# A change to a kernel

A Trainium2 kernel in raw Bass. Each change is traced through the code before it is run; then its result is given, and at the end why.

## The inputs

From the reference program:

~~~python
kernel_name = 'mk_adj_ffn_d1_adj_r2_d27da9'
~~~

The reference program's inputs, by name, type and shape:

~~~text
x: float32 [64, 128, 256]
adj: int32 [128, 128]
L0_gnn_W: float32 [256, 128]
L0_gnn_a: float32 [2, 128, 1]
L0_ffn_gate_w: float32 [16, 256]
L0_ffn_expert_bias: float32 [16]
L0_ffn_shared_gate_up: float32 [512, 256]
L0_ffn_shared_down: float32 [256, 256]
L0_ffn_expert_gate_up: float32 [16, 512, 256]
L0_ffn_expert_down: float32 [16, 256, 256]
~~~

## The kernel

This version passes the check below. Parts that the changes do not touch are left out, as marked.

~~~python
from contextlib import ExitStack
import concourse.bass as bass
from concourse import mybir
ALU = mybir.AluOpType
ACT = mybir.ActivationFunctionType
AX_X = mybir.AxisListType.X
F32 = mybir.dt.float32
F32R = mybir.dt.float32r
BF16 = mybir.dt.bfloat16
I32 = mybir.dt.int32
U32 = mybir.dt.uint32
P = 128
TILES = 64
TOKENS = TILES * P
D = 256
KD = D // P
O = 128
FF = 256
KF = FF // P
E = 16
TOP = 3
EPS = 1e-5
SLOPE = 0.2
NEG = -1e9
GS = 4
GROUPS = TILES // GS
REGION = TOKENS + P
TAG, GATE = D, D + E
ROW = D + 2 * E
LIST_ROWS = E * REGION + P
NO_ROW = 4 * TOKENS * TOP
SLOTS = (TOKENS * TOP + E * (P - 1)) // P
SLOTS += -SLOTS % 4
WIDE = 2 * FF
WX = KD * WIDE + KF * D
RING = 4
C_ID, C_LOW = 0, P
C_IOTA = 2 * P
C_BASE = C_IOTA + E
C_TAG = C_BASE + E
C_TILE = C_TAG + GS
C_PAD = C_TILE + 2
C_ONE = C_PAD + ROW
C_MOVE = C_ONE + E
C_ALL = C_MOVE + E
GROUP_SCATTERS = GS * TOP
# ... lines 47 to 61 left out
def build(nc, x, adj, w, wt, at, gate_wt, bias, weights, consts, out):
    with ExitStack() as ctx:
        def sb(name, shape, dt):
            return ctx.enter_context(nc.sbuf_tensor(name, shape, dt))
        def sem(name):
            return ctx.enter_context(nc.semaphore(name))
        def wait(eng, s, value):
            if isinstance(value, Group):
                value = value + 0
            if not (isinstance(value, int) and value <= 0):
                eng.wait_ge(s, value)
        def wait_alone(eng, s, value):
            value = value if isinstance(value, int) else eng.to_reg(value)
            eng.wait_ge(s_const, 16 * CONSTS)
            eng.wait_ge(s, value)
        lists = nc.dram_tensor("lists", [LIST_ROWS, ROW], F32).ap()
        split_w = nc.dram_tensor("split_w", [E, P, 2, WX], F32).ap()
        routed = nc.dram_tensor("routed", [TOKENS * TOP, D], F32).ap()
# ... lines 80 to 111 left out
        psums = sb("psums", [P, GS], F32)
# ... lines 113 to 130 left out
        before = sb("before", [P, 2, E], BF16)
# ... lines 132 to 156 left out
        bank = [ctx.enter_context(nc.psum_tensor(f"bank{i}", [P, 512], F32)) for i in range(8)]
# ... lines 158 to 183 left out
        s_tp = sem("prob_transposed")
        s_pT = sem("probT_ready")
        s_out = sem("attended")
# ... lines 187 to 189 left out
        s_x2T = sem("x2T_ready")
        s_lg = sem("logits")
        s_ez = sem("exp_logits")
        s_rt = [sem(f"route_step{i}") for i in range(13)]
        s_rk = sem("ranks")
        s_pos = [sem(f"position_step{i}") for i in range(4)]
        s_scat = [sem(f"scattered{i}") for i in range(2)]
# ... lines 197 to 220 left out
        CONSTS = 7
        xg = x.rearrange("(g j) p d -> g p j d", j=GS)
        class Group:
            def __init__(self, eng, twice, k, sums):
                self.eng, self.twice, self.k, self.sums = eng, twice, k, sums
            def at(self, k):
                return Group(self.eng, self.twice, self.k + k, self.sums)
            def __add__(self, k):
                if self.k + k not in self.sums:
                    self.sums[self.k + k] = self.eng.snap(self.twice + (self.k + k), min_val=0, max_val=GROUPS + 8)
                return self.sums[self.k + k]
            def __sub__(self, k):
                return self + -k
            def __rmul__(self, times):
                return times * self.twice + times * self.k
        def later(n, k):
            return n + k if isinstance(n, int) else n.at(k)
        def each_group(eng, body):
            for n in range(-4, 2):
                body(n, n % 2, n // 2)
            with eng.Fori(1, (GROUPS - 4) // 2) as i:
                sums = {}
                body(Group(eng, 2 * i, 0, sums), 0, i)
                body(Group(eng, 2 * i, 1, sums), 1, i)
            for n in range(GROUPS - 4, GROUPS):
                body(n, n % 2, n // 2)
        def ahead(n, p, r, lag):
            if isinstance(n, int) and not 0 <= n + lag < GROUPS:
                return None
            return later(n, lag), (p + lag) % 2, r + (p + lag) // 2
        def stages(eng, *parts):
            def step(n, p, r):
                for lag, part in parts:
                    g = ahead(n, p, r, lag)
                    if g is not None:
                        part(*g)
            each_group(eng, step)
        DRAIN = 3
# ... lines 259 to 272 left out
        def kind(j, in_b, lag):
            if not isinstance(j, int):
                return "list" if in_b else "shared"
            return "list" if 0 <= j + lag < SLOTS else "shared" if SLOTS <= j + lag < SLOTS + TILES else None
        block = ctx.enter_context(nc.Block())
        @block.sync
        def _(sp):
# ... lines 280 to 282 left out
            def load_x(c, p, r):
                wait(sp, s_x[p], 16 * r)
                sp.dma_start(X1[:, bass.ds(4 * c, 4), :], xg[bass.ds(c, 1)].squeeze(0)).then_inc(s_x[p], 16)
            def load_weights(m):
                wait(sp, s_wlo, m)
                sp.dma_start(wst[:], weights[bass.ds(m + 0, 1)].squeeze(0)).then_inc(s_win, 16)
            def store_weights(e, p, r):
                sp.wait_ge(s_whi, e + 2)
                sp.wait_ge(s_wlo, e + 2)
                sp.dma_start(split_w[bass.ds(e + 0, 1)].squeeze(0), ring[:, p].bitcast(F32)).then_inc(s_wout[p], 16)
# ... lines 293 to 298 left out
            def expert_weights(n, p, r):
                load_weights(later(n, 1))
                store_weights(n, p, r)
            stages(sp, (0, expert_weights))
            sp.wait_ge(s_rows, 1)
            pad = cs[:, C_PAD:C_PAD + ROW]
# ... lines 305 to 318 left out
            def load_tile(j, u):
                sp.reg_load(first_row, table[0:1, 1, bass.ds(j, 1)])
                row = sp.snap(first_row, min_val=0, max_val=E * REGION)
                wait(sp, s_tx, j - 3)
                wait(sp, s_dest, j - 3)
                sp.dma_start(xs[u][:], lists[bass.ds(row, P), :]).then_inc(s_xl[u], 16)
            def next_expert(j):
                first = sp.value_load(table[0:1, 2, bass.ds(j, 1)], min_val=0, max_val=1)
                with sp.If(first == 1):
                    e = sp.value_load(table[0:1, 0, bass.ds(j, 1)], min_val=0, max_val=E - RING)
                    sp.wait_ge(s_dn, j)
                    sp.wait_ge(s_w, 16 * (e + RING - 1))
                    sp.dma_start(ring[:, bass.ds((e + RING - 1) % RING, 1)].squeeze(1).bitcast(F32),
                                 split_w[bass.ds(e + RING - 1, 1)].squeeze(0)).then_inc(s_w, 16)
                with sp.Else():
                    pass
# ... lines 335 to 361 left out
        def _(pool):
            def scatter(a, p, r):
                wait_alone(pool, s_pos[3], a + 1)
                for j in range(GS):
                    for k in range(TOP):
                        i = TOP * j + k
                        nc.gpsimd.indirect_dma_start(
                            out=lists, out_offset=bass.IndirectOffsetOnAxis(ap=pos[p][:, i:i + 1], axis=0),
                            in_=x2[p][:, j, :], in_offset=None).then_inc(s_scat[p], 16)
            stages(pool, (0, scatter))
            def take_dest(j, u, r):
                wait_alone(pool, s_xl[u], 16 * r + 16)
                wait(pool, s_ys[u], 16 * r)
                e = pool.value_load(table[0:1, 0, bass.ds(j, 1)], min_val=0, max_val=E - 1)
                nc.gpsimd.tensor_copy(dest[u][:], xs[u][:, bass.ds(e + TAG, 1)])
                nc.gpsimd.tensor_copy(gate_j[u][:], xs[u][:, bass.ds(e + GATE, 1)]).then_inc(s_dest, 1)
            def scatter_y(j, u):
                wait_alone(pool, s_y, j + 1)
                pool.wait_ge(s_dest, j + 1)
                nc.gpsimd.indirect_dma_start(
                    out=routed, out_offset=bass.IndirectOffsetOnAxis(ap=dest[u][:, 0:1], axis=0),
                    in_=ysb[u][:], in_offset=None, bounds_check=TOKENS * TOP - 1,
                    oob_is_err=False).then_inc(s_ys[u], 16)
            def add_routed(t, u, r0):
                pool.wait_ge(s_yl[u], 16 * r0 + 16)
                for k in range(1, TOP):
                    if k > 1:
                        pool.wait_ge(s_acc, (TOP - 1) * t + k - 1)
                    nc.gpsimd.tensor_tensor(yr[:, u, 0:D], yr[:, u, 0:D], yr[:, u, k * D:(k + 1) * D],
                                            ALU.add).then_inc(s_acc, 1)
            pool.wait_ge(s_rows, 1)
            def step_b(j, u, r, in_b):
                if kind(j, in_b, -3) == "list":
                    scatter_y(j - 3, (u - 3) % 4)
                if kind(j, in_b, 0) == "list":
                    take_dest(j, u, r)
                if kind(j, in_b, -3) == "shared":
                    add_routed(j - 3 - SLOTS, (u - 3) % 4, r + (u - 3) // 4 - SLOTS // 4)
            each_tile(pool, step_b)
        @block.scalar
        def _(act):
            nc.scalar.preload_act_table_set("natural_log_exp_and_others")
            act.wait_ge(s_const, 16 * CONSTS)
            def split_high(m, p, r):
                act.wait_ge(s_win, 16 * m + 16)
                if isinstance(m, int) and m == 0:
                    nc.scalar.activation(shared[:, 0], wst[:], ACT.Copy).then_inc(s_whi, 1)
                    return
                wait(act, s_wout[p], 16 * r)
                nc.scalar.activation(ring[:, p, 0], wst[:], ACT.Copy).then_inc(s_whi, 1)
            def guess(steps, variance, nw, g):
                act.wait_ge(variance, g + 1)
                nc.scalar.activation(nw[:, 1], nw[:, 0], ACT.Ln).then_inc(steps[0], 1)
                act.wait_ge(steps[0], g + 1)
                nc.scalar.activation(nw[:, 2], nw[:, 1], ACT.Exp, scale=-0.5).then_inc(steps[1], 1)
            def guess1(g, p, r):
                guess(s_ex1, s_ln1[2], nw1, g)
            def guess2(b, p, r):
                guess(s_ex2, s_x1[4], nw2, b)
            def exp_logits(a, p, r):
                act.wait_ge(s_lg, a + 1)
                wait(act, s_rt[0], a)
                nc.scalar.activation(ez[:].rearrange("p j e -> p (j e)"), p_lg, ACT.Exp, scale=-1.0).then_inc(s_ez, 1)
            def slope(b, p, r):
                act.wait_ge(s_nb, b + 1)
                nc.scalar.activation(att[:].rearrange("p j n -> p (j n)"), p_n[:], ACT.Copy, scale=SLOPE).then_inc(s_slope, 1)
            def exp_scores(b, p, r):
                act.wait_ge(s_att[2], b + 1)
                wait(act, s_tp, b)
                for j in range(GS):
                    last = nc.scalar.activation(prob[:, j], att[:, j], ACT.Exp, bias=nmax[:, j:j + 1],
                                                accum_out=psums[:, j:j + 1])
                last.then_inc(s_exp, 1)
            def norm1(c, p, r):
                act.wait_ge(s_ln1[6], c + 1)
                wait(act, s_t1, c - 1)
                for j in range(GS):
                    last = nc.scalar.activation(xn1[:, p, j], X1[:, bass.ds(4 * c + j, 1)].squeeze(1), ACT.Identity,
                                                bias=ln1[:, p, j, 1:2], scale=ln1[:, p, j, 0:1])
                last.then_inc(s_xn1, 1)
            def copy_probT(b, p, r):
                act.wait_ge(s_tp, b + 1)
                wait(act, s_out, b)
                nc.scalar.activation(probT[:].rearrange("p j e -> p (j e)"), p_pt[:], ACT.Copy).then_inc(s_pT, 1)
            def copy_xnT(c, p, r):
                act.wait_ge(s_t1, c + 1)
                wait(act, s_h, c)
                nc.scalar.activation(xnT[:, 0], p_t[0][:], ACT.Copy)
                nc.scalar.activation(xnT[:, 1], p_t[1][:], ACT.Copy).then_inc(s_xnT, 1)
            def copy_h(c, p, r):
                act.wait_ge(s_h, c + 1)
                wait(act, s_out, c - 1)
                wait(act, s_x1[1], c - 1)
                for i in range(2):
                    last = nc.scalar.activation(hsb[:, p, 2 * i:2 * i + 2],
                                                p_h[i][:, 0:2 * (O + 2)].rearrange("p (j n) -> p j n", j=2), ACT.Copy)
                last.then_inc(s_hsb, 1)
            def norm2(b, p, r):
                act.wait_ge(s_x1[8], b + 1)
                wait(act, s_scat[p], 16 * GROUP_SCATTERS * r)
                for j in range(GS):
                    t = 4 * b + j
                    last = nc.scalar.activation(x2[p][:, j, 0:D], X1[:, bass.ds(t, 1)].squeeze(1), ACT.Identity,
                                                bias=ln2[:, bass.ds(t, 1), 1], scale=ln2[:, bass.ds(t, 1), 0])
                last.then_inc(s_x2, 1)
            def copy_x2T(b, p, r):
                act.wait_ge(s_t2, b + 1)
                wait(act, s_lg, b)
                nc.scalar.activation(x2T[:, 0], p_t[0][:], ACT.Copy)
                nc.scalar.activation(x2T[:, 1], p_t[1][:], ACT.Copy).then_inc(s_x2T, 1)
            def split_next(n, p, r):
                split_high(later(n, 1), p, r)
            split_high(0, 0, 0)
            stages(act, (3, norm1), (0, split_next), (3, copy_xnT), (2, exp_scores), (1, guess2), (3, copy_h),
                   (2, copy_probT), (1, norm2), (3, slope), (4, guess1), (1, copy_x2T), (1, exp_logits))
            act.wait_ge(s_rows, 1)
            for e in range(1, E, 2):
                c = act.value_load(counts_i[0:1, e:e + 1], min_val=0, max_val=TOKENS)
                act.dma_start(lists[bass.ds(c + e * REGION, P), :], cs[:, C_PAD:C_PAD + ROW]).then_inc(s_pad[1], 16)
            def tile_high(j, u):
                act.wait_ge(s_tx, j + 1)
                nc.scalar.activation(xTh[:, u % 2].rearrange("p k t -> p (k t)"), p_xT[u % 2][:, 0:D],
                                     ACT.Copy).then_inc(s_xh, 1)
            def hidden_high(j, u):
                act.wait_ge(s_th, j + 1)
                nc.scalar.activation(hTh[:, u % 2].rearrange("p k t -> p (k t)"), p_hT[u % 2][:, 0:FF],
                                     ACT.Copy).then_inc(s_hh, 1)
            def silu(j, u):
                act.wait_ge(s_gu, j + 1)
                nc.scalar.activation(gate[:, u % 2], p_gu[u % 2][:, 0:FF], ACT.Silu).then_inc(s_sg, 1)
            def result(j, u, r):
                act.wait_ge(s_dn, j + 1)
                wait(act, s_ys[u], 16 * r)
                act.wait_ge(s_dest, j + 1)
                nc.scalar.activation(ysb[u][:], p_y[u % 2][:, 0:D], ACT.Copy, scale=gate_j[u][:, 0:1]).then_inc(s_y, 1)
            def norm_shared(j, u):
                t = j - SLOTS
                wait(act, s_tx, j - 3)
                if isinstance(j, int) and j < SLOTS + 4:
                    act.wait_ge(s_dest, j - 3)
                nc.scalar.activation(xs[u][:, 0:D], X1[:, bass.ds(t, 1)].squeeze(1), ACT.Identity,
                                     bias=ln2[:, bass.ds(t, 1), 1], scale=ln2[:, bass.ds(t, 1), 0]).then_inc(s_xsh, 1)
            tile_high(0, 0)
            tile_high(1, 1)
            def step_b(j, u, r, in_b):
                if kind(j, in_b, -3) == "list":
                    result(j - 3, (u - 3) % 4, r + (u - 3) // 4)
                if kind(j, in_b, -1):
                    hidden_high(j - 1, (u - 1) % 4)
                if kind(j, in_b, 3) == "shared":
                    norm_shared(j + 3, (u + 3) % 4)
                if kind(j, in_b, 0):
                    silu(j, u)
                if kind(j, in_b, 2):
                    tile_high(j + 2, (u + 2) % 4)
            each_tile(act, step_b)
        @block.vector
        def _(dve):
            dve.wait_ge(s_const, 16 * CONSTS)
            nc.vector.tensor_copy(low_ones[:, 0:P], cs[:, C_LOW:C_LOW + P])
            nc.vector.memset(low_ones[:, P:2 * P], 1.0)
            nc.vector.memset(before[:, 0], 0.0)
            nc.vector.tensor_copy(tagbase[:], cs[:, C_TAG:C_TAG + GS])
            nc.vector.tensor_scalar(mask[:], adj_i[:], -1.0, 1.0, ALU.mult, ALU.add).then_inc(s_prep, 1)
            dve.wait_ge(s_prep, 1)
            nc.vector.tensor_scalar(mask[:], mask[:], NEG, None, ALU.mult).then_inc(s_prep, 1)
            dve.wait_ge(s_wa, 1)
            nc.vector.tensor_copy(wext[:, :, O:O + 2],
                                  p_h[0][:, 0:2 * KD].rearrange("p (k c) -> p k c", k=KD)).then_inc(s_prep, 1)
            def split_low(m, p):
                dve.wait_ge(s_whi, m + 1)
                first = isinstance(m, int) and m == 0
                dst = shared if first else ring[:, p]
                nc.vector.tensor_tensor(dst[:, 1], wst[:], dst[:, 0].bitcast(F32), ALU.subtract).then_inc(s_wlo, 1)
            def attention0(b, p, r):
                dve.wait_ge(s_slope, b + 1)
                nc.vector.tensor_tensor(att[:], att[:], p_n[:].rearrange("p (j n) -> p j n", j=GS),
                                        ALU.max).then_inc(s_att[0], 1)
            def attention1(b, p, r):
                dve.wait_ge(s_att[0], b + 1)
                nc.vector.tensor_tensor(att[:], att[:], mask[:].unsqueeze(1).to_broadcast([P, GS, P]),
                                        ALU.add).then_inc(s_att[1], 1)
            def attention2(b, p, r):
                dve.wait_ge(s_att[1], b + 1)
                nc.vector.tensor_reduce(nmax[:], att[:], AX_X, ALU.max, negate=True).then_inc(s_att[2], 1)
            def stats1_0(c, p, r):
                wait_alone(dve, s_x[p], 16 * r + 16)
                for j in range(GS):
                    last = nc.vector.bn_stats(st[:, j], X1[:, bass.ds(4 * c + j, 1)].squeeze(1))
                last.then_inc(s_ln1[0], 1)
            def stats1_1(c, p, r):
                wait_alone(dve, s_ln1[0], c + 1)
                for j in range(GS):
                    last = nc.vector.bn_aggr(mv[:, j], st[:, j])
                last.then_inc(s_ln1[1], 1)
            def stats1_2(c, p, r):
                dve.wait_ge(s_ln1[1], c + 1)
                nc.vector.tensor_scalar(nw1[:, 0], mv[:, :, 1], EPS, None, ALU.add).then_inc(s_ln1[2], 1)
            def newton(k, g, steps, first, nw, mean, scale, shift):
                if k > 0:
                    dve.wait_ge(steps[first + k - 1], g + 1)
                if k == 0:
                    ins = nc.vector.scalar_tensor_tensor(nw[:, 3], nw[:, 0], -0.5, nw[:, 2], ALU.mult, ALU.mult)
                elif k == 1:
                    ins = nc.vector.tensor_tensor(nw[:, 4], nw[:, 3], nw[:, 2], ALU.mult)
                elif k == 2:
                    ins = nc.vector.scalar_tensor_tensor(scale, nw[:, 4], 1.5, nw[:, 2], ALU.add, ALU.mult)
                else:
                    ins = nc.vector.scalar_tensor_tensor(shift, mean, -1.0, scale, ALU.mult, ALU.mult)
                ins.then_inc(steps[first + k], 1)
            def newton1(k):
                def part(c, p, r):
                    if k == 0:
                        dve.wait_ge(s_ex1[1], c + 1)
                        wait(dve, s_xn1, c - 1)
                    newton(k, c, s_ln1, 3, nw1, mv[:, :, 0], ln1[:, p, :, 0], ln1[:, p, :, 1])
                return part
            def newton2(k):
                def part(b, p, r):
                    if k == 0:
                        dve.wait_ge(s_ex2[1], b + 1)
                    newton(k, b, s_x1, 5, nw2, mv2[:, :, 0], ln2[:, bass.ds(4 * b, GS), 0], ln2[:, bass.ds(4 * b, GS), 1])
                return part
            def add_graph0(b, p, r):
                dve.wait_ge(s_out, b + 1)
                nc.vector.reciprocal(rsum[:], psums[:]).then_inc(s_x1[0], 1)
            def add_graph1(b, p, r):
                dve.wait_ge(s_x1[0], b + 1)
                for j in range(GS):
                    xt = X1[:, bass.ds(4 * b + j, 1), 0:O].squeeze(1)
                    nc.vector.scalar_tensor_tensor(xt, p_o[:, j * O:(j + 1) * O], rsum[:, j:j + 1], xt,
                                                   ALU.mult, ALU.add)
                xh = X1[:, bass.ds(4 * b, GS), O:D]
                nc.vector.tensor_tensor(xh, xh, hsb[:, p, :, 0:O], ALU.add).then_inc(s_x1[1], 1)
            def add_graph2(b, p, r):
                wait_alone(dve, s_x1[1], b + 1)
                for j in range(GS):
                    last = nc.vector.bn_stats(st2[:, j], X1[:, bass.ds(4 * b + j, 1)].squeeze(1))
                last.then_inc(s_x1[2], 1)
            def add_graph3(b, p, r):
                wait_alone(dve, s_x1[2], b + 1)
                for j in range(GS):
                    last = nc.vector.bn_aggr(mv2[:, j], st2[:, j])
                last.then_inc(s_x1[3], 1)
            def add_graph4(b, p, r):
                dve.wait_ge(s_x1[3], b + 1)
                nc.vector.tensor_scalar(nw2[:, 0], mv2[:, :, 1], EPS, None, ALU.add).then_inc(s_x1[4], 1)
            def route0(a, p, r):
                dve.wait_ge(s_ez, a + 1)
                nc.vector.tensor_scalar(aff1[:], ez[:], 1.0, None, ALU.add).then_inc(s_rt[0], 1)
            def route1(a, p, r):
                dve.wait_ge(s_rt[0], a + 1)
                nc.vector.reciprocal(aff[:], aff1[:]).then_inc(s_rt[1], 1)
            def route2(a, p, r):
                dve.wait_ge(s_rt[1], a + 1)
                nc.vector.tensor_tensor(score[:], aff[:], bias_s[:].unsqueeze(1).to_broadcast([P, GS, E]),
                                        ALU.add).then_inc(s_rt[2], 1)
            def route3(a, p, r):
                wait_alone(dve, s_rt[2], a + 1)
                for j in range(GS):
                    last = nc.vector.max(top8[:, j], score[:, j])
                last.then_inc(s_rt[3], 1)
            def route4(a, p, r):
                wait_alone(dve, s_rt[3], a + 1)
                for j in range(GS):
                    last = nc.vector.max_index(topi[:, j], top8[:, j], score[:, j])
                last.then_inc(s_rt[4], 1)
            def route5(a, p, r):
                dve.wait_ge(s_rt[4], a + 1)
                nc.vector.tensor_copy(topf[:], topi[:, :, 0:TOP]).then_inc(s_rt[5], 1)
            def route6(a, p, r):
                dve.wait_ge(s_rt[5], a + 1)
                iota = cs[:, C_IOTA:C_IOTA + E].unsqueeze(1).to_broadcast([P, TOP, E])
                for j in range(GS):
                    last = nc.vector.tensor_tensor(onehot[:, j], topf[:, j].unsqueeze(2).to_broadcast([P, TOP, E]),
                                                   iota, ALU.is_equal)
                last.then_inc(s_rt[6], 1)
            def route7(a, p, r):
                dve.wait_ge(s_rt[6], a + 1)
                with nc.allow_low_precision("zeros and ones"):
                    nc.vector.tensor_reduce(taken[:], onehot[:].rearrange("p j k e -> p j e k"), AX_X,
                                            ALU.add).then_inc(s_rt[7], 1)
            def route8(a, p, r):
                dve.wait_ge(s_rt[7], a + 1)
                nc.vector.tensor_tensor(sel[:], taken[:], aff[:], ALU.mult)
                nc.vector.tensor_reduce(newly[:], taken[:].rearrange("p j e -> p e j"), AX_X, ALU.add)
                nc.vector.scalar_tensor_tensor(tag1[:], onehot[:, :, 2], 2.0, taken[:], ALU.mult,
                                               ALU.add).then_inc(s_rt[8], 1)
            def route9(a, p, r):
                dve.wait_ge(s_rt[8], a + 1)
                nc.vector.tensor_tensor(tag2[:], tag1[:], onehot[:, :, 1], ALU.add)
                with nc.allow_low_precision("whole numbers up to 64"):
                    nc.vector.tensor_tensor(before[:, 1 - p], before[:, p], newly[:], ALU.add)
                nc.vector.tensor_reduce(den[:, 0], sel[:], AX_X, ALU.add).then_inc(s_rt[9], 1)
            def route10(a, p, r):
                dve.wait_ge(s_rt[9], a + 1)
                nc.vector.tensor_tensor(x2[p][:, :, TAG:GATE], tag2[:],
                                        tagbase[:].unsqueeze(2).to_broadcast([P, GS, E]), ALU.add)
                nc.vector.tensor_scalar(den[:, 1], den[:, 0], 1e-9, None, ALU.add).then_inc(s_rt[10], 1)
            def route11(a, p, r):
                dve.wait_ge(s_rt[10], a + 1)
                nc.vector.tensor_scalar(tagbase[:], tagbase[:], float(TOP * GS * P), None, ALU.add)
                nc.vector.reciprocal(den[:, 2], den[:, 1]).then_inc(s_rt[11], 1)
            def route12(a, p, r):
                dve.wait_ge(s_rt[11], a + 1)
                nc.vector.tensor_tensor(x2[p][:, :, GATE:ROW], aff[:], den[:, 2].unsqueeze(2).to_broadcast([P, GS, E]),
                                        ALU.mult).then_inc(s_rt[12], 1)
            def positions0(a, p, r):
                dve.wait_ge(s_rk, a + 1)
                nc.vector.tensor_tensor(rankb[:], p_rk.rearrange("p (j e) -> p j e", j=GS),
                                        cs[:, C_BASE:C_BASE + E].unsqueeze(1).to_broadcast([P, GS, E]),
                                        ALU.add).then_inc(s_pos[0], 1)
            def positions1(a, p, r):
                dve.wait_ge(s_pos[0], a + 1)
                for j in range(GS):
                    last = nc.vector.tensor_tensor(selpos[:, j], onehot[:, j],
                                                   rankb[:, j].unsqueeze(1).to_broadcast([P, TOP, E]), ALU.mult)
                last.then_inc(s_pos[1], 1)
            def positions2(a, p, r):
                dve.wait_ge(s_pos[1], a + 1)
                nc.vector.tensor_reduce(posf[:], selpos[:], AX_X, ALU.add).then_inc(s_pos[2], 1)
            def positions3(a, p, r):
                dve.wait_ge(s_pos[2], a + 1)
                nc.vector.tensor_copy(pos[p][:], posf[:].rearrange("p j k -> p (j k)")).then_inc(s_pos[3], 1)
            def split_next(n, p, r):
                split_low(later(n, 1), p)
            split_low(0, 0)
            stages(dve, (2, attention0), (1, add_graph0), (0, route0), (1, add_graph1), (0, route1), (2, attention1),
                   (0, route2), (1, add_graph2), (0, route3), (2, attention2), (0, route4), (1, add_graph3),
                   (0, route5), (1, add_graph4), (4, stats1_0), (1, newton2(0)), (0, route6), (1, newton2(1)),
                   (4, stats1_1), (1, newton2(2)), (0, route7), (1, newton2(3)), (4, stats1_2), (0, route8),
                   (0, route9), (0, route10), (0, route11), (0, route12), (0, split_next), (4, newton1(0)),
                   (0, positions0), (4, newton1(1)), (0, positions1), (4, newton1(2)), (0, positions2),
                   (4, newton1(3)), (0, positions3))
            dve.wait_ge(s_cnt, 1)
            nc.vector.tensor_copy(cnt[:], bank[7][:, 0:E]).then_inc(s_tb, 1)
            dve.wait_ge(s_tb, 1)
            nc.vector.tensor_scalar(ntf[:], cnt[:], 1.0 / P, (P - 1) / 2 / P, ALU.mult, ALU.add).then_inc(s_tb, 1)
            nc.vector.tensor_copy(counts_i[:], cnt[0:1, :])
            dve.wait_ge(s_tb, 2)
            nc.vector.tensor_copy(nti[:], ntf[:]).then_inc(s_tb, 1)
            dve.wait_ge(s_tb, 3)
            nc.vector.tensor_scalar(ntf[:], nti[:], 1.0, None, ALU.max).then_inc(s_tb, 1)
            dve.wait_ge(s_tb, 4)
            nc.vector.tensor_tensor_scan(cum[:], cs[:, C_ONE:C_ONE + E], ntf[:], 0.0, ALU.mult, ALU.add)\
                .then_inc(s_tb, 1)
            dve.wait_ge(s_tb, 5)
            jt = cs[:, C_TILE:C_TILE + 2]
            nc.vector.tensor_tensor(ended[:], cum[:].unsqueeze(1).to_broadcast([P, 2, E]),
                                    jt.unsqueeze(2).to_broadcast([P, 2, E]), ALU.is_le).then_inc(s_tb, 1)
            dve.wait_ge(s_tb, 6)
            nc.vector.tensor_tensor(tmp3[:], ended[:], cs[:, C_MOVE:C_MOVE + E].unsqueeze(1).to_broadcast([P, 2, E]),
                                    ALU.mult)
            nc.vector.tensor_reduce(ej[:, 0], ended[:], AX_X, ALU.add)
            nc.vector.tensor_tensor(tmp2[:], ended[:], ntf[:].unsqueeze(1).to_broadcast([P, 2, E]),
                                    ALU.mult).then_inc(s_tb, 1)
            dve.wait_ge(s_tb, 7)
            nc.vector.tensor_reduce(tv[:, 3], tmp3[:], AX_X, ALU.add)
            nc.vector.tensor_reduce(ej[:, 1], tmp2[:], AX_X, ALU.add).then_inc(s_tb, 1)
            dve.wait_ge(s_tb, 8)
            nc.vector.tensor_tensor(ej[:, 2], jt, ej[:, 1], ALU.subtract)
            nc.vector.tensor_tensor(ej[:, 3], jt, ej[:, 1], ALU.is_equal)
            nc.vector.tensor_scalar(ej[:, 4], ej[:, 0], float(REGION), None, ALU.mult)
            nc.vector.tensor_scalar(ej[:, 6], ej[:, 0], float(E - RING), None, ALU.is_le)
            nc.vector.tensor_scalar(tv[:, 0], ej[:, 0], float(E - 1), None, ALU.min).then_inc(s_tb, 1)
            dve.wait_ge(s_tb, 9)
            nc.vector.scalar_tensor_tensor(ej[:, 5], ej[:, 2], float(P), ej[:, 4], ALU.mult, ALU.add)
            nc.vector.tensor_tensor(tv[:, 2], ej[:, 3], ej[:, 6], ALU.mult).then_inc(s_tb, 1)
            dve.wait_ge(s_tb, 10)
            nc.vector.tensor_scalar(tv[:, 1], ej[:, 5], float(E * REGION), None, ALU.min).then_inc(s_tb, 1)
            dve.wait_ge(s_tb, 12)
            nc.vector.tensor_copy(table[:, 0:2].rearrange("p v j -> p (v j)"), bank[6][0:1, :])
            nc.vector.tensor_copy(table[:, 2:4].rearrange("p v j -> p (v j)"), bank[5][0:1, :]).then_inc(s_rows, 1)
            def weights_in(j):
                e = dve.value_load(table[0:1, 0, bass.ds(j, 1)], min_val=0, max_val=E - 1)
                dve.wait_ge(s_w, 16 * (e + 1))
            def tile_low(j, u):
                dve.wait_ge(s_xh, j + 1)
                nc.vector.tensor_tensor(xTl[:, u % 2].rearrange("p k t -> p (k t)"), p_xT[u % 2][:, 0:D],
                                        xTh[:, u % 2].rearrange("p k t -> p (k t)").bitcast(F32),
                                        ALU.subtract).then_inc(s_xlo, 1)
            def hidden_low(j, u):
                dve.wait_ge(s_hh, j + 1)
                nc.vector.tensor_tensor(hTl[:, u % 2].rearrange("p k t -> p (k t)"), p_hT[u % 2][:, 0:FF],
                                        hTh[:, u % 2].rearrange("p k t -> p (k t)").bitcast(F32),
                                        ALU.subtract).then_inc(s_hl, 1)
            def multiply(j, u):
                dve.wait_ge(s_sg, j + 1)
                nc.vector.tensor_tensor(hid[:, u % 2], p_gu[u % 2][:, FF:WIDE], gate[:, u % 2],
                                        ALU.mult).then_inc(s_hid, 1)
            def finish(j, u):
                t = j - SLOTS
                xt = X1[:, bass.ds(t, 1)].squeeze(1)
                dve.wait_ge(s_acc, (TOP - 1) * (t + 1))
                dve.wait_ge(s_xsh, t + 1)
                nc.vector.tensor_tensor(xt, yr[:, u, 0:D], xt, ALU.add).then_inc(s_fin, 1)
                dve.wait_ge(s_fin, 2 * t + 1)
                dve.wait_ge(s_dn, j + 1)
                nc.vector.tensor_tensor(xt, p_y[u % 2][:, 0:D], xt, ALU.add).then_inc(s_fin, 1)
            dve.wait_ge(s_rows, 1)
            weights_in(0)
            tile_low(0, 0)
            weights_in(1)
            tile_low(1, 1)
            def step_b(j, u, r, in_b):
                if kind(j, in_b, -3) == "shared":
                    finish(j - 3, (u - 3) % 4)
                if kind(j, in_b, -1):
                    hidden_low(j - 1, (u - 1) % 4)
                if kind(j, in_b, 0):
                    multiply(j, u)
                if kind(j, in_b, 2) == "list":
                    weights_in(j + 2)
                if kind(j, in_b, 2):
                    tile_low(j + 2, (u + 2) % 4)
            each_tile(dve, step_b)
        @block.tensor
        def _(pe):
            pe.wait_ge(s_const, 16 * CONSTS)
            for k in range(KD):
                last = nc.tensor.matmul(p_h[0][:, 2 * k:2 * k + 2], wts[:, k * P:(k + 1) * P], ats[:],
                                        start=True, stop=True)
            last.then_inc(s_wa, 1)
            pe.wait_ge(s_prep, 3)
            def score_sums(b, p, r):
                pe.wait_ge(s_hsb, b + 1)
                wait(pe, s_pT, b)
                for j in range(GS):
                    dst = p_n[:, j * P:(j + 1) * P]
                    nc.tensor.matmul(dst, hsb[:, p, j, O + 1:O + 2].to_broadcast([P, P]), ident, start=True, stop=False)
                    last = nc.tensor.matmul(dst, ident, hsb[:, p, j, O:O + 1].to_broadcast([P, P]),
                                            start=False, stop=True)
                last.then_inc(s_nb, 1)
            def transpose_prob(b, p, r):
                pe.wait_ge(s_exp, b + 1)
                for j in range(GS):
                    last = nc.tensor.transpose(p_pt[:, j * P:(j + 1) * P], prob[:, j], ident)
                last.then_inc(s_tp, 1)
            def transpose_xn1(c, p, r):
                pe.wait_ge(s_xn1, c + 1)
                wait(pe, s_x2T, c - 2)
                wait(pe, s_xnT, c)
                for k in range(KD):
                    for j in range(GS):
                        last = nc.tensor.transpose(p_t[k][:, j * P:(j + 1) * P], xn1[:, p, j, k * P:(k + 1) * P], ident)
                last.then_inc(s_t1, 1)
            def attend(b, p, r):
                pe.wait_ge(s_pT, b + 1)
                wait(pe, s_x1[1], b)
                for j in range(GS):
                    last = nc.tensor.matmul(p_o[:, j * O:(j + 1) * O], probT[:, j], hsb[:, p, j, 0:O],
                                            start=True, stop=True)
                last.then_inc(s_out, 1)
            def ranks(a, p, r):
                pe.wait_ge(s_rt[7], a + 1)
                nc.tensor.matmul(p_rk, lower, taken[:].rearrange("p j e -> p (j e)"), start=True, stop=False)
                for j in range(GS - 1):
                    n = GS - 1 - j
                    nc.tensor.matmul(p_rk[:, (j + 1) * E:].rearrange("p (j e) -> p j e", j=n), ones,
                                     taken[:, j:j + 1].to_broadcast([P, n, E]), start=False, stop=False)
                nc.tensor.matmul(p_rk.rearrange("p (j e) -> p j e", j=GS), ones,
                                 before[:, p:p + 1].to_broadcast([P, GS, E]), start=False, stop=True).then_inc(s_rk, 1)
            def project(c, p, r):
                pe.wait_ge(s_xnT, c + 1)
                wait(pe, s_hsb, c)
                for j in range(GS):
                    for k in range(KD):
                        last = nc.tensor.matmul(p_h[j // 2][:, (j % 2) * (O + 2):(j % 2 + 1) * (O + 2)],
                                                xnT[:, k, j * P:(j + 1) * P], wext[:, k],
                                                start=(k == 0), stop=(k == KD - 1))
                last.then_inc(s_h, 1)
            def transpose_x2(b, p, r):
                pe.wait_ge(s_x2, b + 1)
                for k in range(KD):
                    for j in range(GS):
                        last = nc.tensor.transpose(p_t[k][:, j * P:(j + 1) * P], x2[p][:, j, k * P:(k + 1) * P], ident)
                last.then_inc(s_t2, 1)
            def logits(b, p, r):
                pe.wait_ge(s_x2T, b + 1)
                wait(pe, s_ez, b)
                for j in range(GS):
                    for k in range(KD):
                        last = nc.tensor.matmul(p_lg[:, j * E:(j + 1) * E], x2T[:, k, j * P:(j + 1) * P], gws[:, k],
                                                start=(k == 0), stop=(k == KD - 1))
                last.then_inc(s_lg, 1)
            stages(pe, (3, transpose_xn1), (3, project), (2, transpose_prob), (2, attend), (3, score_sums),
                   (0, ranks), (1, transpose_x2), (1, logits))
            pe.wait_ge(s_rt[12], GROUPS)
            pe.wait_ge(s_pos[3], GROUPS)
            nc.tensor.matmul(bank[7][:, 0:E], ones, before[:, GROUPS % 2], start=True, stop=True).then_inc(s_cnt, 1)
            pe.wait_ge(s_tb, 11)
            for v in range(4):
                for h in range(2):
                    at0 = (v % 2) * 2 * P + h * P
                    last = nc.tensor.matmul(bank[6 - v // 2][0:1, at0:at0 + P], tv[:, v, h:h + 1], ident,
                                            start=True, stop=True)
            last.then_inc(s_tb, 1)
            pe.wait_ge(s_rows, 1)
            def transpose_tile(j, u, r, what):
                if what == "list":
                    pe.wait_ge(s_xl[u], 16 * r + 16)
                else:
                    pe.wait_ge(s_xsh, j - SLOTS + 1)
                for k in range(KD):
                    last = nc.tensor.transpose(p_xT[u % 2][:, k * P:(k + 1) * P], xs[u][:, k * P:(k + 1) * P], ident)
                last.then_inc(s_tx, 1)
            ring_w = ring[:].rearrange("p r h c -> p (r h c)")
            places = [pe.alloc_register(f"place{i}") for i in range(4)]
            def load_place(j, u):
                pe.reg_load(places[u], table[0:1, 3, bass.ds(j, 1)])
            def product(dst, xh, xl, u, what, at0, width, first, last_one):
                if what == "shared":
                    wh, wl = (shared[:, h, at0:at0 + width] for h in range(2))
                else:
                    place = pe.snap(places[u], min_val=0, max_val=(RING - 1) * 2 * WX)
                    wh, wl = (ring_w[:, bass.ds(place + (h * WX + at0), width)] for h in range(2))
                nc.tensor.matmul(dst, xh, wh, start=first, stop=False)
                nc.tensor.matmul(dst, xl, wh, start=False, stop=False)
                return nc.tensor.matmul(dst, xh, wl, start=False, stop=last_one)
            def gate_up(j, u, what, k):
                if k == 0:
                    pe.wait_ge(s_xlo, j + 1)
                last = product(p_gu[u % 2][:, 0:WIDE], xTh[:, u % 2, k], xTl[:, u % 2, k], u, what, k * WIDE, WIDE,
                               k == 0, k == KD - 1)
                if k == KD - 1:
                    last.then_inc(s_gu, 1)
            def transpose_hidden(j, u):
                pe.wait_ge(s_hid, j + 1)
                for k in range(KF):
                    last = nc.tensor.transpose(p_hT[u % 2][:, k * P:(k + 1) * P], hid[:, u % 2, k * P:(k + 1) * P], ident)
                last.then_inc(s_th, 1)
            def down(j, u, what):
                pe.wait_ge(s_hl, j + 1)
                for k in range(KF):
                    last = product(p_y[u % 2][:, 0:D], hTh[:, u % 2, k], hTl[:, u % 2, k], u, what,
                                   KD * WIDE + k * D, D, k == 0, k == KF - 1)
                last.then_inc(s_dn, 1)
            load_place(0, 0)
            transpose_tile(0, 0, 0, "list")
            transpose_tile(1, 1, 0, "list")
            def step_b(j, u, r, in_b):
                what = kind(j, in_b, 0)
                if what:
                    gate_up(j, u, what, 0)
                    gate_up(j, u, what, 1)
                if kind(j, in_b, -1):
                    transpose_hidden(j - 1, (u - 1) % 4)
                if kind(j, in_b, -2):
                    down(j - 2, (u - 2) % 4, kind(j, in_b, -2))
                if kind(j, in_b, 2):
                    transpose_tile(j + 2, (u + 2) % 4, r + (u + 2) // 4, kind(j, in_b, 2))
                if kind(j, in_b, 1) == "list":
                    load_place(j + 1, (u + 1) % 4)
            each_tile(pe, step_b)
def kernel(x, adj, L0_gnn_W, L0_gnn_a, L0_ffn_gate_w, L0_ffn_expert_bias, L0_ffn_shared_gate_up,
           L0_ffn_shared_down, L0_ffn_expert_gate_up, L0_ffn_expert_down):
    import numpy as np
    import concourse.bacc as bacc
    from concourse.bass_utils import run_bass_kernel_spmd
    def chunks(a):
        n, kp, m = a.shape
        return a.reshape(n, kp // P, P, m).transpose(0, 2, 1, 3).reshape(n, P, -1)
    gate_up = np.concatenate([np.asarray(L0_ffn_shared_gate_up)[None], np.asarray(L0_ffn_expert_gate_up)])
    down = np.concatenate([np.asarray(L0_ffn_shared_down)[None], np.asarray(L0_ffn_expert_down)])
    weights = np.concatenate([chunks(gate_up.transpose(0, 2, 1)), chunks(down.transpose(0, 2, 1))], axis=2)
    w = np.asarray(L0_gnn_W)
    arrays = {
        "x": np.asarray(x),
        "adj": np.asarray(adj),
        "w": chunks(w[None])[0].reshape(P, KD, O),
        "wt": w.T,
        "at": np.asarray(L0_gnn_a)[:, :, 0].T,
        "gate_wt": chunks(np.asarray(L0_ffn_gate_w).T[None])[0].reshape(P, KD, E),
        "bias": np.broadcast_to(np.asarray(L0_ffn_expert_bias), (P, E)),
        "weights": weights,
        "consts": constants(),
    }
    arrays = {f"in_{k}": np.ascontiguousarray(v) for k, v in arrays.items()}
    nc = bacc.Bacc("TRN2", target_bir_lowering=False, num_devices=1)
    aps = [nc.dram_tensor(k, v.shape, mybir.dt.from_np(v.dtype), kind="ExternalInput").ap() for k, v in arrays.items()]
    out = nc.dram_tensor("out_0", (TILES, P, D), F32, kind="ExternalOutput").ap()
    build(nc, *aps, out)
    r = run_bass_kernel_spmd(nc, [arrays], core_ids=[0])
    return r.results[0]["out_0"]
~~~

## The check

Each version is built for the chip and then run in the instruction-level simulator with its race detector on. The run must end, and the outputs must be finite and agree with the reference within bounds. A version can fail by a data race, a semaphore race, a deadlock, NaN or inf, wrong values, a read of memory that it has not written, or a refusal by the build. The simulator fills memory that was never written with NaN and refuses most reads of bytes that still belong to an earlier tile.

## Change 1, to the kernel above

~~~diff
--- before.py
+++ after.py
@@ -472,8 +472,8 @@
             def split_next(n, p, r):
                 split_high(later(n, 1), p, r)
             split_high(0, 0, 0)
-            stages(act, (3, norm1), (0, split_next), (3, copy_xnT), (2, exp_scores), (1, guess2), (3, copy_h),
-                   (2, copy_probT), (1, norm2), (3, slope), (4, guess1), (1, copy_x2T), (1, exp_logits))
+            stages(act, (0, exp_logits), (3, norm1), (2, exp_scores), (3, copy_xnT), (2, copy_probT), (0, split_next),
+                   (3, copy_h), (1, guess2), (4, guess1), (1, norm2), (3, slope), (1, copy_x2T))
             act.wait_ge(s_rows, 1)
             for e in range(1, E, 2):
                 c = act.value_load(counts_i[0:1, e:e + 1], min_val=0, max_val=TOKENS)
@@ -686,13 +686,13 @@
             def split_next(n, p, r):
                 split_low(later(n, 1), p)
             split_low(0, 0)
-            stages(dve, (2, attention0), (1, add_graph0), (0, route0), (1, add_graph1), (0, route1), (2, attention1),
-                   (0, route2), (1, add_graph2), (0, route3), (2, attention2), (0, route4), (1, add_graph3),
-                   (0, route5), (1, add_graph4), (4, stats1_0), (1, newton2(0)), (0, route6), (1, newton2(1)),
-                   (4, stats1_1), (1, newton2(2)), (0, route7), (1, newton2(3)), (4, stats1_2), (0, route8),
-                   (0, route9), (0, route10), (0, route11), (0, route12), (0, split_next), (4, newton1(0)),
-                   (0, positions0), (4, newton1(1)), (0, positions1), (4, newton1(2)), (0, positions2),
-                   (4, newton1(3)), (0, positions3))
+            stages(dve, (1, add_graph0), (2, attention0), (3, newton1(0)), (2, attention1), (3, newton1(1)),
+                   (0, route0), (2, attention2), (3, newton1(2)), (0, route1), (3, newton1(3)), (0, route2),
+                   (4, stats1_0), (0, route3), (0, route4), (1, add_graph1), (0, route5), (4, stats1_1), (0, route6),
+                   (4, stats1_2), (0, route7), (1, add_graph2), (0, route8), (1, add_graph3), (0, route9),
+                   (1, add_graph4), (0, positions0), (0, route10), (0, positions1), (0, route11), (1, newton2(0)),
+                   (0, positions2), (1, newton2(1)), (0, route12), (1, newton2(2)), (0, positions3), (1, newton2(3)),
+                   (0, split_next))
             dve.wait_ge(s_cnt, 1)
             nc.vector.tensor_copy(cnt[:], bank[7][:, 0:E]).then_inc(s_tb, 1)
             dve.wait_ge(s_tb, 1)
@@ -844,8 +844,8 @@
                         last = nc.tensor.matmul(p_lg[:, j * E:(j + 1) * E], x2T[:, k, j * P:(j + 1) * P], gws[:, k],
                                                 start=(k == 0), stop=(k == KD - 1))
                 last.then_inc(s_lg, 1)
-            stages(pe, (3, transpose_xn1), (3, project), (2, transpose_prob), (2, attend), (3, score_sums),
-                   (0, ranks), (1, transpose_x2), (1, logits))
+            stages(pe, (0, logits), (3, transpose_xn1), (2, transpose_prob), (0, ranks), (3, project), (2, attend),
+                   (3, score_sums), (1, transpose_x2))
             pe.wait_ge(s_rt[12], GROUPS)
             pe.wait_ge(s_pos[3], GROUPS)
             nc.tensor.matmul(bank[7][:, 0:E], ones, before[:, GROUPS % 2], start=True, stop=True).then_inc(s_cnt, 1)
~~~

### Trace

1. The diff, hunk by hunk.
   - ACT list: `exp_logits` goes from lag 1 to lag 0 and to the front. `split_next`, `copy_xnT`, `exp_scores`, `guess2`, `copy_h`, `copy_probT` and `guess1` are reordered. It touches p_lg, ez, xnT, att, prob, hsb, nw1, nw2, x2.
   - DVE list: `newton1(0..3)` goes from lag 4 to lag 3. The `add_graph`, `route`, `positions` and `newton2` parts are interleaved anew, and `split_next` is last. It touches nw1, mv, ln1, p_o, p_rk, x2, pos, before.
   - PE list: `logits` goes from lag 1 to lag 0 and to the front. `ranks` moves before `project`. It touches p_lg, p_rk, p_h, p_t, x2T.

2. Range of the loops. GROUPS is 16. `each_group` runs n = -4..1 unrolled, n = 2..11 in `Fori`, then 12..15. Lag 3 gives `newton1` c = 0 at n = -3 and c = 15 at n = 12. Lag 0 gives `logits` b = 0 at n = 0 and b = 15 at n = 15. Inside `Fori` the largest index is 11 + 4 = 15. Every group is visited once, and `ahead` recomputes p for each new lag.

3. Does `newton1` at lag 3 read its own group's values? At step n it handles c = n+3.
   - `guess1(n+3)` ran in ACT step n-1 after `s_ln1[2] >= n+4`, and `newton1(0)` waits `s_ex1[1] >= c + 1` = n+4.
   - `stats1_1(n+4)` overwrites mv and `stats1_2(n+4)` overwrites nw1[:,0], both after `newton1(3)` of n+3 in the new DVE list. The Trainium skill states that VectorE's queue is strict FIFO.
   - `guess1(n+4)` writes nw1[:,1:3] only at `s_ln1[2] >= n+5`, raised behind that `newton1`.
   - First trip: n = -4 runs stats and guess for 0, and n = -3 runs `newton1` for 0, then stats for 1. The values match.
   - ln1[p] is protected by `wait(dve, s_xn1, c - 1)`.

4. The logits path at lag 0. At step n = 5, `logits(5)` waits `s_x2T >= 6`, raised by `copy_x2T(5)` in step 4.
   - `exp_logits(5)` waits `s_lg >= 6`, and `route0(5)` waits `s_ez >= 6`.
   - x2T is rewritten by `copy_x2T(6)` in step 5 after `wait(act, s_lg, b)` = 6, hence after `logits(5)`.
   - p_lg is rewritten only after `wait(pe, s_ez, b)`. ez is closed by `wait(act, s_rt[0], a)`.

5. p_t serves both transposes. `transpose_xn1(n+3)` waits `s_x2T >= n+1`, so `copy_x2T(n)` has read it. `transpose_x2(n+1)` waits `s_x2 >= n+2`; `norm2(n+1)` sits behind `copy_xnT(n+3)` in ACT's new order. Both readers are covered.

6. Is psums overwritten early? `exp_scores(n+2)` waits `s_att[2] >= n+3`. `add_graph0(n+1)` is first in the DVE list, ahead of `attention2(n+2)`, so rsum is taken first. p_o: `attend(n+2)` waits `s_x1[1] >= n+2`, raised by `add_graph1(n+1)`. hsb: `copy_h(n+3)` waits `s_out >= n+2` and `s_x1[1] >= n+2`, closing both readers of n+1.

7. att, p_n and p_pt.
   - `slope(n+3)` follows `exp_scores(n+2)` in ACT, and its result is used by `attention0` one step later.
   - `score_sums(n+3)` waits `s_pT >= n+3`, which is behind `attention0(n+2)`.
   - `transpose_prob(b)` waits for `exp_scores(b)`, which follows `copy_probT(b-1)`.

8. The scatter waits only for `s_pos[3]`, yet it reads x2 columns written by `route12`. In the new list `positions2` precedes `route12`. Can `positions3` signal first? `route12` still comes before `positions3`, with `newton2(2)` between. FIFO order puts its write before the increment, in the manner of `route8`, whose single increment covers three outputs. pos[p] and x2[p] reuse is behind `s_scat[p]` in `norm2(a)`, then `s_ez`, then the route chain.

9. before and taken. `ranks(n)` waits `s_rt[7] >= n+1` and reads before[p], written by `route9(n-1)`. `route9(n)` writes before[1-p], read on PE by `ranks(n-1)`; `positions0(n-1)` waited `s_rk >= n`. `route7(n+1)` follows `positions0(n)`. `route10` reads tagbase before `route11` raises it.

10. mv2 and nw2. `add_graph4(n+1)` precedes `newton2(0)`, which waits `s_ex2[1] >= n+2`. `guess2` waits `s_x1[4] >= n+2`. The `newton2` of the preceding group finished its reads one step earlier.

11. Cycle check at step n.
   - `logits(n)` and `exp_logits(n)` need only step n-1. DVE then passes `attention`, `newton1` and `route0`, which release `norm1` and `exp_scores`. PE does `transpose_xn1` and `transpose_prob`.
   - DVE reaches `route7` without needing PE's `ranks`. `ranks(n)` and `project(n+3)` follow, then `copy_h`, whose `s_x1[1]` comes from `add_graph1`, before `route7`.
   - `guess2` needs `add_graph4`, which precedes `positions0`. `newton2`, `norm2`, `transpose_x2` and `copy_x2T` close the step. `slope` needs `score_sums`, ahead of `transpose_x2` in PE.
   - `split_low(n+1)` needs `split_high(n+1)`, which needs the load released by `split_low(n)`. No cycle.

12. PSUM bank sharing. The lines that place p_lg, p_rk and p_h are left out.
   - `project(n+3)` can now run beside `positions0(n)`; that matters only if p_rk lies in a bank of p_h.
   - If p_lg shares a bank with p_h, `exp_logits(n)` precedes `copy_xnT(n+3)`, which releases `project`; `logits(n)` follows `score_sums(n+2)`, behind the last `copy_h`.
   - If p_lg and p_rk share one bank, `ranks(n)` is behind `s_ez`, and `logits(n+1)` is behind `newton2(3)` of n+1, which now follows `positions0(n)`. The PE groups run one after another, so no first-matmul flag cuts another open group.
   The printed lines show no conflict; one hidden layout remains a risk.

13. The tail. PE waits `s_rt[12] >= 16` and `s_pos[3] >= 16` before bank 7 is reused. before[0] then holds `route9(15)`'s result.

14. Weighing. No printed hazard stays open. The riskiest new access is the scatter's read of the gates from `route12`, closed by `positions3` behind it on the same FIFO. The `newton1` shift is closed by `s_ex1[1]` and the DVE order. The forecast is a pass, with residual doubt over the hidden bank of p_rk.

Verdict before the run: it passes the check (chance of passing: 77 in 100).

### Result

The version passed the check.

## Why change 1 passed

A near version failed with a data race:

~~~text
RaceCondition: Single-core race (core 0)
WRITE(psums) without proper synchronization with prior op READ(psums) which is DVE instruction #58, but this WRITE is only synchronized with DVE instructions through #53.
Prior Instruction I-3462 : DVE Reciprocal wait:S[attended]>=1 out=[dt.float32@rsum_set:[[4, 128], [1, 4]]] in=[dt.float32@psums_set:[[4, 128], [1, 4]]]  update:S[x1_step0]++1
Current Instruction I-2253 : ACT Activation wait:S[prob_transposed]>=1 out=[dt.float32@prob_set:[[512, 128], [1, 128]], dt.float32@psums_set:[[4, 128], [1, 1]]] in=[dt.float32@att_set:[[512, 128], [1, 128]], dt.float32@nmax_set:[[4, 128], [1, 1]], 1, 0] func=ActivationFunctionType.Exp 
~~~

From that version to this one:

~~~diff
--- before.py
+++ after.py
@@ -687,11 +687,11 @@
                 split_low(later(n, 1), p)
             split_low(0, 0)
-            stages(dve, (2, attention0), (3, newton1(0)), (2, attention1), (3, newton1(1)), (0, route0),
-                   (2, attention2), (3, newton1(2)), (0, route1), (3, newton1(3)), (0, route2), (4, stats1_0),
-                   (0, route3), (1, add_graph0), (0, route4), (1, add_graph1), (0, route5), (4, stats1_1),
-                   (0, route6), (4, stats1_2), (0, route7), (1, add_graph2), (0, route8), (1, add_graph3),
-                   (0, route9), (1, add_graph4), (0, positions0), (0, route10), (0, positions1), (0, route11),
-                   (1, newton2(0)), (0, positions2), (1, newton2(1)), (0, route12), (1, newton2(2)), (0, positions3),
-                   (1, newton2(3)), (0, split_next))
+            stages(dve, (1, add_graph0), (2, attention0), (3, newton1(0)), (2, attention1), (3, newton1(1)),
+                   (0, route0), (2, attention2), (3, newton1(2)), (0, route1), (3, newton1(3)), (0, route2),
+                   (4, stats1_0), (0, route3), (0, route4), (1, add_graph1), (0, route5), (4, stats1_1), (0, route6),
+                   (4, stats1_2), (0, route7), (1, add_graph2), (0, route8), (1, add_graph3), (0, route9),
+                   (1, add_graph4), (0, positions0), (0, route10), (0, positions1), (0, route11), (1, newton2(0)),
+                   (0, positions2), (1, newton2(1)), (0, route12), (1, newton2(2)), (0, positions3), (1, newton2(3)),
+                   (0, split_next))
             dve.wait_ge(s_cnt, 1)
             nc.vector.tensor_copy(cnt[:], bank[7][:, 0:E]).then_inc(s_tb, 1)
~~~

The easiest place to break is `psums`, allocated once as `[P, GS]`. In step n, `exp_scores` writes it for group n+2, while `add_graph0` reads it through `reciprocal(rsum[:], psums[:])` for group n+1. `exp_scores` waits for no `s_x1` step; its only DVE wait is `act.wait_ge(s_att[2], b + 1)`. That wait covers the read only if `(1, add_graph0)` stands before `(2, attention2)` in the DVE list. The version puts it first. The Trainium skill states that VectorE's queue is strict FIFO and that an engine instruction's semaphore update fires on its completion, so `s_att[2]` at n+3 puts `add_graph0(n+1)` behind it.

The near version put `(1, add_graph0)` after `(0, route3)`, behind `attention2`. Its message names that pair for the first groups: the Reciprocal waiting `attended>=1` is `add_graph0(0)`, DVE instruction #58, and the Activation waiting `prob_transposed>=1` is `exp_scores(1)`, synchronized only through #53. Counted from the start of the DVE block in the near version's order, `attention2(1)` is #51 and #53 is `newton1(3)` of group 2. `norm1(2)`, which stands before `exp_scores(1)` on ACT, waits for that one through `s_ln1[6]`, so the synchronization reaches two instructions past `attention2(1)` but still stops short of #58. The other wait, `s_tp >= 1`, goes back only to the preceding group's transposes. The kernel before the change was protected in the same way, with `add_graph0` second in the list. The rule comes from the code's wait and the message; the FIFO fact comes from the skill. Nothing ran on a chip.

The trace in hindsight. Step 6 decided it: "`add_graph0(n+1)` is first in the DVE list, ahead of `attention2(n+2)`" is the line the near run confirms. Step 14 named the scatter's read of the gates as riskiest instead, although `psums` had already been closed.
Step 6 is false in "closing both readers of n+1": `hsb` has three readers, `attend`, `add_graph1` and `score_sums`. The third is also closed, since `score_sums(n+1)` stands ahead of `attend(n+1)` on the PE queue and `copy_h` waits `s_out >= n+2`.
Step 12 rested on left-out lines for the banks of p_lg, p_rk and p_h; the pass settles that doubt for the simulator only.

To carry over. When the stages of a software pipeline are reordered, check for each single-buffered tile that its last reader still stands before the instruction whose semaphore the next writer waits on, as with `psums`, `add_graph0` and `attention2` here.
